# A change to a kernel

A Trainium2 kernel in raw Bass. Each change is traced through the code before it is run; then its result is given, and at the end why.

## The inputs

From the reference program:

~~~python
kernel_name = 'mk_flamingo_gated_d2_seqx_r8_f4e8b2'
~~~

The reference program's inputs, by name, type and shape:

~~~text
x: float32 [4, 256, 256]
ctx_2048: float32 [4, 256, 256]
mask_BxS2_bk0: bool [4, 256]
g_xattn: float32 [2]
g_ffn: float32 [2]
L0_ffn_gate_w: float32 [256, 8]
L0_ffn_w1: float32 [8, 256, 896]
L0_ffn_w2: float32 [8, 896, 256]
L0_ffn_w3: float32 [8, 256, 896]
L1_xattn_norm_w: float32 [256]
L1_xattn_wq: float32 [256, 256]
L1_xattn_wk: float32 [256, 256]
L1_xattn_wv: float32 [256, 256]
L1_xattn_wo: float32 [256, 256]
L1_xattn_wg: float32 [256, 256]
L1_ffn_A: float32 [64, 16, 256]
L1_ffn_B: float32 [64, 256, 16]
L1_ffn_W: float32 [256, 256]
L1_ffn_bias: float32 [256]
~~~

## The kernel

This version passes the check below. Parts that the changes do not touch are left out, as marked.

~~~python
from contextlib import ExitStack
import concourse.bass as bass
from concourse import mybir
from concourse.alu_op_type import AluOpType as ALU
ACT = mybir.ActivationFunctionType
F32 = mybir.dt.float32
F32R = mybir.dt.float32r
BF16 = mybir.dt.bfloat16
I32 = mybir.dt.int32
U32 = mybir.dt.uint32
U8 = mybir.dt.uint8
AX_X = mybir.AxisListType.X
RMAX = bass.bass_isa.ReduceOp.max
P = 128
B, S, D = 4, 256, 256
T = B * S // P
TB = S // P
KD = D // P
FP8_MAX, ACT_EPS, W_EPS = 448.0, 1e-4, 1e-6
LN_EPS, RMS_EPS = 1e-5, 1e-6
E_N, M_F, TOPK = 8, 896, 2
MH = M_F // 2
JF = M_F // P
# ... lines 24 to 26 left out
NOV = 12
NSTEP = E_N * JF
# ... lines 29 to 37 stand in the diff
X2_BANK = [6, 2]
X3_BANK, Q_BANK = [0, 2, 0], [4, 6, 2]
WE = 2 * KD * M_F + JF * D
WP = WE // W_PIECES
RAW, SLOTS_T = 3, 4
SLOT0 = len(range(0, E_N, RAW))
ROWS0 = 16 * len(PIECES) * len(range(0, E_N, 2))
BANK = 512
NH, HD = 16, 16
# ... lines 47 to 65 stand in the diff
    out = a["out"]
    ctx = ExitStack()
    with ctx:
# ... lines 69 to 72 left out
        def dram(name, shape, dt=F32):
            return nc.dram_tensor(name, shape, dt, kind="Internal").ap()
        X = sb("X", [P, T, D])
        W_at = nc.sbuf_base
        W = sb("W", [P, E_N * WE])
        SCR_at = nc.sbuf_base
        SCR = sb("SCR", [P, 4608])
        assert SCR_at == W_at + 4 * E_N * WE and nc.sbuf_base == SCR_at + 4 * 4608
        def float32r(name, at, n):
            return nc.alloc_sbuf_tensor_at(name, [P, n], F32R, offset=W_at + 4 * at)
        ident = sb("ident", [P, P])
        ident_bf = sb("ident_bf", [P, P], BF16)
# ... lines 85 to 97 left out
        psum = [PS[:, i * BANK:(i + 1) * BANK] for i in range(8)]
        psbf = [x.bitcast(BF16) for x in psum]
        at = [0]
        def small(n):
            at[0] += n
            assert at[0] <= SM.shape[1]
            return SM[:, at[0] - n:at[0]]
# ... lines 105 to 137 left out
        late = [(RAW + 1) * WE]
# ... lines 139 to 151 left out
        def early(n):
            late[0] += n
            assert late[0] <= E_N * WE
            return W[:, late[0] - n:late[0]]
        ctx_rows, xn, xs, mag, cs = (early(T * D) for _ in range(5))
        kv_raw = early(2 * KD * D).rearrange("p (w t d) -> p w t d", w=2, t=KD)
# ... lines 158 to 164 stand in the diff
            post[where][0] += n
            assert post[where][0] <= post[where][1]
            return post[where][0] - n
        def room(where, n):
            at = room_at(where, n)
# ... lines 170 to 177 stand in the diff
        wo_wide_room = room("last", KD * NH * 32)
        wo_wide = wo_wide_room.rearrange("p (t h w) -> p t h w", t=KD, h=NH)
# ... lines 180 to 194 stand in the diff
        spread = room("last", NC * P).rearrange("p (c m) -> p c m", c=NC)
# ... lines 196 to 211 stand in the diff
        x4T_whole = [wo_wide_room[:, i * D:(i + 1) * D].rearrange("p (k s) -> p k s", k=KD) for i in range(2)]
        vecs2, picked, u_s, uT_whole_flat = (f_room((1 + i) * AR, AR) for i in range(4))
        uT_flat, uT_lo_flat = (float32r(name, f_at + i * AR, AR) for name, i in (("uT_high", 5), ("uT_low", 6)))
        uT, uT_whole, uT_lo = (x.rearrange("p (j s) -> p j s", j=JA) for x in (uT_flat, uT_whole_flat, uT_lo_flat))
        norm2 = f_room(7 * AR, NA)
# ... lines 217 to 225 stand in the diff
        from_rows = lambda x: x.rearrange("p (a r) -> p a r", r=NR)
        prep_dst = [by_row(aT[:, n // 2, :])[:, (n % 2) * HALF:(n % 2 + 1) * HALF, :] for n in range(4)]
        prep_lo = [by_row(aT_lo[:, n // 2, :])[:, (n % 2) * HALF:(n % 2 + 1) * HALF, :] for n in range(4)]
        prep_view = [from_rows] * 4 + [lambda x: x] * 5
        prep_src.append([w_raw[:, o, k * P:(k + 1) * P] for k in range(KD) for o in range(KD)])
# ... lines 231 to 234 left out
        prep_scale = [1.0] * 5 + [1.0 / RTOP ** 2] * 4
        prep_dst += [bT[:, 2 * n:2 * n + 2, :].rearrange("p j d -> p (j d)") for n in range(JA // 2)]
        nw = small(KD)
        rms = small(T)
# ... lines 239 to 252 stand in the diff
        qxT = SCR[:, 2048:3072].bitcast(BF16).rearrange("p (k t) -> p k t", k=KD)
        qcT = SCR[:, 3072:4096].bitcast(BF16).rearrange("p (k t) -> p k t", k=KD)
        xnT = xs.rearrange("p (k t) -> p k t", k=KD)
        gate_w = SCR[:, 4096:4096 + KD * E_N].rearrange("p (k e) -> p k e", k=KD)
# ... lines 257 to 268 left out
        go = SCR[:, 512:512 + M_F]
        ho = SCR[:, 1408:1408 + M_F]
        hoT = SCR[:, 2304:2304 + M_F].rearrange("p (j s) -> p j s", j=JF)
        yo = SCR[:, 3200:3200 + D]
# ... lines 273 to 282 stand in the diff
        s_w = [sem(f"expert_landed_in_slot{i}") for i in range(RAW)]
        s_const = sem("constants_made")
# ... lines 285 to 305 left out
        s_scc = sem("ctx_scaled")
# ... lines 307 to 328 left out
        s_kvT, s_kvTc = sem("kv_transposed"), sem("kv_transposes_copied")
        s_kv, s_kvc = sem("kv_products_done"), sem("kv_products_copied")
        s_kpart = sem("key_parts_made")
        s_maskrow = sem("mask_row_made")
        s_kvst, s_kpst = sem("values_and_rows_stored"), sem("key_parts_stored")
        s_prew = sem("layer1_weights_landed")
        s_ffw = sem("ffn1_weights_landed")
        s_kp = sem("keys_packed")
# ... lines 337 to 341 left out
        s_q, s_qh, s_qp = sem("q_done"), sem("q_high_done"), sem("q_parts_done")
        s_qst, s_qpk = ([sem(f"{x}{h}") for h in range(2)] for x in ("q_parts_stored", "q_packed"))
# ... lines 344 to 352 left out
        s_S, s_mx = sem("scores_done"), sem("score_max_done")
        s_nm, s_nmp, s_nmc, s_nmd = sem("max_parts_done"), sem("max_transposed"), sem("max_copied"), sem("max_rows_landed")
# ... lines 355 to 357 left out
        chain, chain2, chain4 = (sem(x) for x in ("max_part_steps", "normalise_steps", "route_steps"))
# ... lines 359 to 362 left out
        s_alone = sem("waits_that_stand_alone")
# ... lines 364 to 366 left out
        def _(sp):
# ... lines 368 to 371 left out
            sp.dma_start(gates[:, 0:2], a["g_xattn"].unsqueeze(0).to_broadcast([P, 2])).then_inc(s_g, 16)
            sp.dma_start(gates[:, 2:4], a["g_ffn"].unsqueeze(0).to_broadcast([P, 2])).then_inc(s_g, 16)
# ... lines 374 to 376 left out
            sp.dma_start(mask_u8, a["mask_BxS2_bk0"].rearrange("b s -> (b s)").unsqueeze(0)).then_inc(s_mask, 16)
            sp.dma_start(nw, a["L1_xattn_norm_w"].rearrange("(k p) -> p k", p=P), allow_slow_non_contiguous=True).then_inc(s_mask, 16)
            sp.dma_start(bias_row[0:1, :], a["L1_ffn_bias"].unsqueeze(0)).then_inc(s_mask, 16)
# ... lines 380 to 398 left out
            sp.dma_start(ROW_d[0:1, :], mask_row).then_inc(s_kvst, 16)
            sp.dma_start(ROW_d[1:2, :], one_row).then_inc(s_kvst, 16)
            for e in range(RAW, E_N):
# ... lines 402 to 415 stand in the diff
            sp.dma_start(v_rows.rearrange("p (t d) -> p t d", d=D), V_d.rearrange("(t p) d -> p t d", p=P)).then_inc(s_vr, 16)
            sp.wait_ge(s_eid, 1)
            n_over = sp.value_load(over_i[0:1, 0:1], min_val=0, max_val=NOV)
            with sp.If(0 < n_over):
                with sp.Fori(0, NOV) as i:
                    with sp.If(i < n_over):
# ... lines 422 to 424 left out
                        for n, w in enumerate(("L0_ffn_w1", "L0_ffn_w3")):
                            sp.dma_start(W[:, n * h:(n + 1) * h].rearrange("p (k f) -> p k f", k=KD),
                                         a[w][bass.ds(e, 1)].rearrange("o (k p) f -> p (o k) f", p=P)).then_inc(s_w[0], 16)
                        sp.dma_start(W[:, 2 * h:WE].rearrange("p (j d) -> p j d", j=JF),
                                     a["L0_ffn_w2"][bass.ds(e, 1)].rearrange("o (j p) d -> p (o j) d", p=P)).then_inc(s_w[0], 16)
                sp.sem_inc(s_alone, 1)
            sp.wait_ge(s_moe, 1)
            sp.wait_ge(s_last, 1)
# ... lines 433 to 452 stand in the diff
            for j in range(KD):
                sp.dma_start(b_raw[:, j, :].rearrange("p (a r) -> p a r", r=NR),
# ... lines 455 to 457 left out
            def store(t):
                sp.wait_ge(s_fin, t + 1)
                sp.dma_start(out.rearrange("b s d -> (b s) d")[bass.ds(t * P, P), :], X[:, bass.ds(t, 1), :].rearrange("p t d -> p (t d)")).then_inc(s_out, 16)
# ... lines 461 to 464 left out
        def _(pool):
            steps = [0]
            def link(ins):
                steps[0] += 1
                ins.then_inc(s_poolc, 1)
                pool.wait_ge(s_poolc, steps[0])
# ... lines 471 to 507 left out
            def gate_parts():
# ... lines 509 to 511 left out
                for j in range(3):
                    last = nc.gpsimd.tensor_copy(values[:, :, 2 + j], gate_rest)
                    if j < 2:
                        link(last)
                        link(nc.gpsimd.tensor_tensor(gate_rest, gate_rest, values[:, :, 2 + j], ALU.subtract))
                last.then_inc(s_gv, 1)
# ... lines 518 to 533 stand in the diff
                for c, (first, n) in enumerate(PIECES):
                    col = column(e, c)
                    nc.gpsimd.indirect_dma_start(xg[e % 2][0:n, c, :], None, XN_d[:, :],
                                                 bass.IndirectOffsetOnAxis(ap=tok_i[0:n, col:col + 1], axis=0)).then_inc(s_rows[e % 2], 16)
            def add(e):
                if e:
                    pool.wait_ge(s_sc, 16 * len(PIECES) * e)
                for c, (first, n) in enumerate(PIECES):
                    col = column(e, c)
                    pool.wait_ge(s_ys, len(PIECES) * e + c + 1)
                    nc.gpsimd.indirect_dma_start(ACC_d[:, :], bass.IndirectOffsetOnAxis(ap=sc_i[0:n, col:col + 1], axis=0),
                                                 ys[e % 2][0:n, c, :], None, compute_op=ALU.add).then_inc(s_sc, 16)
            def widen_values(b):
                nc.gpsimd.tensor_copy(v_wide[:, :, :, 0:HD],
# ... lines 548 to 554 stand in the diff
                heads = spread.rearrange("p c (h w) -> p c h w", w=32)
                nc.gpsimd.affine_select(out=heads, in_=heads, compare_op=ALU.not_equal, fill=1.0,
# ... lines 557 to 560 left out
                nc.gpsimd.tensor_copy(wo_wide[:, :, :, 0:HD], l1_raw[:, 2, :, :].rearrange("p t (h d) -> p t h d", d=HD)).then_inc(s_wop, 1)
# ... lines 562 to 582 left out
            with pool.If(0 < n_over):
                pool.wait_ge(s_tab, 2)
                pool.sem_inc(s_ov_tiles, 1)
                with pool.Fori(0, NOV) as i:
                    with pool.If(i < n_over):
                        nc.gpsimd.tensor_copy(idx_col, tok_i[:, bass.ds(i + NCOL, 1)]).then_inc(s_ov_index, 1)
                        nc.gpsimd.tensor_copy(sc_col, sc_i[:, bass.ds(i + NCOL, 1)]).then_inc(s_ov_index, 1)
                        pool.wait_ge(s_ov_index, 2 * i + 2)
                        pool.sem_inc(s_alone, 1)
                        nc.gpsimd.indirect_dma_start(xo, None, XN_d[:, :], bass.IndirectOffsetOnAxis(ap=idx_col, axis=0)).then_inc(s_rows[0], 16)
                        pool.wait_ge(s_ys, i + NCOL + 1)
                        pool.sem_inc(s_alone, 1)
# ... lines 595 to 597 left out
                        pool.sem_inc(s_ov_tiles, 1)
                pool.sem_inc(s_alone, 1)
            pool.sem_inc(s_last, 1)
# ... lines 601 to 608 left out
            def x4T_low(t, u):
                pool.wait_ge(s_fTc, t + 1)
                nc.gpsimd.tensor_tensor(x4T_lo[u], x4T_whole[u], x4T[u].bitcast(F32), ALU.subtract).then_inc(s_xlo, 1)
            def routed(t, u):
# ... lines 613 to 615 left out
                nc.gpsimd.tensor_tensor(u_s.rearrange("p (a r) -> p a r", r=NR), bc(routes[u], NR),
                                        v_sum[u].unsqueeze(1).to_broadcast([P, NA, NR]), ALU.mult).then_inc(s_u, 1)
            def uT_low(t):
                for h in range(2):
                    pool.wait_ge(s_uTw, 2 * t + h + 1)
                    half = slice(4 * h, 4 * h + 4)
                    nc.gpsimd.tensor_tensor(uT_lo[:, half, :], uT_whole[:, half, :], uT[:, half, :].bitcast(F32), ALU.subtract).then_inc(s_ulo, 1)
# ... lines 623 to 642 left out
        def _(act):
# ... lines 644 to 647 left out
            act.wait_ge(s_kvT, 1)
            for n in range(2):
                nc.scalar.activation(kv_wT[:, n, :, :], psum[n].rearrange("p (k c) -> p k c", k=KD), ACT.Copy).then_inc(s_kvTc, 1)
            act.wait_ge(s_kvT, 2)
            for n in range(4):
                nc.scalar.activation(ctxT[:, n // 2, (n % 2) * BANK:(n % 2 + 1) * BANK], psum[2 + n], ACT.Copy).then_inc(s_kvTc, 1)
            act.wait_ge(s_scc, 1)
            for n in range(NB):
                last = nc.scalar.activation(cs[:, n * P:(n + 1) * P], ctx_rows[:, n * P:(n + 1) * P], ACT.Copy, scale=qs_c[:, n:n + 1])
            last.then_inc(s_scc, 1)
            for n, bank in enumerate((0, 1, 6, 7)):
                act.wait_ge(s_kv, n + 1)
                nc.scalar.activation(k32[:, n * BANK:(n + 1) * BANK], psum[bank], ACT.Copy).then_inc(s_kvc, 1)
            def split_high(e, n):
# ... lines 662 to 667 left out
                part = slice(n * WP, (n + 1) * WP)
                nc.scalar.activation(w_hi[e % 2][:, part], wt(e)[:, part], ACT.Copy).then_inc(s_whi, 1)
            act.wait_ge(s_tr, 1)
            for k in range(KD):
                nc.scalar.activation(qxT[:, k, :], psbf[4 + k][:, 0:T * P], ACT.Copy).then_inc(s_trc, 1)
# ... lines 673 to 775 left out
            for i, tiles in enumerate(CHUNKS):
                at, n = tiles[0] * P, len(tiles) * P
# ... lines 778 to 865 left out
        def _(v):
            steps = [0]
            def link(ins):
                steps[0] += 1
                ins.then_inc(s_v, 1)
                v.wait_ge(s_v, steps[0])
# ... lines 872 to 946 left out
            for t in range(T):
                v.wait_ge(s_blk, t + 1)
                for n in range(TB):
                    part = slice(t * D + n * P, t * D + (n + 1) * P)
# ... lines 951 to 966 left out
            def split_low(e, n):
                v.wait_ge(s_whi, W_PIECES * e + n + 1)
                part = slice(n * WP, (n + 1) * WP)
# ... lines 970 to 1019 left out
            nc.vector.tensor_tensor(oh_lane, lane_no_bf.unsqueeze(1).to_broadcast([P, N2, P]), bc(lane_bf, P), ALU.is_equal).then_inc(s_oh, 1)
# ... lines 1021 to 1024 left out
            def list_tokens(tab, part, link):
                link(nc.vector.tensor_copy(tok_f[:, part], tab[:, 0, :]))
                link(nc.vector.scalar_tensor_tensor(tok_f[:, part], tab[:, 1, :], float(P), tok_f[:, part], ALU.mult, ALU.add))
                nc.vector.tensor_scalar(tok_i[:, part], tok_f[:, part], -1.0, 0.0, ALU.add, ALU.max).then_inc(s_tok, 1)
# ... lines 1029 to 1037 left out
            list_gates(psum[7][:, 0:3 * NCOL].rearrange("p (a i) -> p a i", a=3), slice(0, NCOL), link).then_inc(s_tab, 1)
# ... lines 1039 to 1049 left out
            def x_low(e):
                v.wait_ge(s_xhi, e + 1)
                nc.vector.tensor_tensor(xT_lo[e % 2], banks(6), xT_hi[e % 2].bitcast(F32), ALU.subtract).then_inc(s_xlo2, 1)
# ... lines 1053 to 1056 left out
            def h_low(n):
                v.wait_ge(s_hhi, n + 1)
                nc.vector.tensor_tensor(hT_lo[:, n % SLOTS_T, :], h_s[n % 2], hT_hi[:, n % SLOTS_T, :].bitcast(F32), ALU.subtract).then_inc(s_hlo, 1)
# ... lines 1060 to 1078 left out
            with v.If(0 < n_over):
# ... lines 1080 to 1100 left out
                list_gates(tab_ov[:, 2:5, :], slice(NCOL, NALL), link_over).then_inc(s_tab, 1)
# ... lines 1102 to 1111 left out
                v.sem_inc(s_alone, 1)
# ... lines 1113 to 1133 left out
            for tiles in CHUNKS[1:]:
                normalise(x3n, tiles).then_inc(s_x3n, 1)
# ... lines 1136 to 1170 stand in the diff
                v.wait_ge(chain2, b + 1)
                nc.vector.reciprocal(inv[0:NH, :], inv_raw[0:NH, :]).then_inc(s_r, 1)
            def apply_inverses(b, g, u):
                v.wait_ge(s_rp, 2 * b + g + 1)
                half = attn[u][:, 2 * g:2 * g + 2, :].rearrange("p c l -> p (c l)")
                nc.vector.tensor_tensor(half, half, psum[7], ALU.mult).then_inc(s_an, 1)
            def gate_out(b):
# ... lines 1178 to 1180 left out
                nc.vector.scalar_tensor_tensor(o_tmp, psum[7], tg[:, 1:2], gate_s[:, bass.ds(b * TB * D, TB * D)], ALU.mult, ALU.mult).then_inc(s_og, 1)
            def map_weights(n):
# ... lines 1183 to 1185 left out
                nc.vector.scalar_tensor_tensor(prep_lo[n], prep_view[n](psum[n % 2]), prep_scale[n], prep_dst[n].bitcast(F32), ALU.mult, ALU.subtract).then_inc(s_prepc, 1)
            def norm_tile(t, u):
                if not isinstance(t, int) or t >= 2:
                    v.wait_ge(s_fT, t - 1)
                nc.vector.tensor_scalar(x4n[u], X[:, bass.ds(t, 1), :].rearrange("p t d -> p (t d)"), mean_of(t), rstd[:, bass.ds(t, 1)],
                                        ALU.subtract, ALU.mult).then_inc(s_xf, 1)
            def mean_of(t):
                return mv[:, bass.ds(t, 1), 0:1].rearrange("p t o -> p (t o)")
# ... lines 1194 to 1214 stand in the diff
                        gate_out(b - 1)
                    if not ahead and hp == 1:
                        v.wait_ge(s_oe, B // 2)
                        variances(EARLY)
                    if not ahead and hp == 4:
# ... lines 1220 to 1231 stand in the diff
            for n in range(len(prep_dst) - 2, len(prep_dst)):
                map_weights(n)
# ... lines 1234 to 1237 left out
            def route(t, u):
                k = [0]
                def step(ins):
# ... lines 1241 to 1243 left out
                    v.sem_inc(s_alone, 1)
                v.wait_ge(s_sq, t + 1)
                nc.vector.tensor_reduce(norm2, vecs2.rearrange("p (a r) -> p a r", r=NR), AX_X, ALU.add).then_inc(s_ar, 1)
                v.wait_ge(s_ar, t + 1)
                v.sem_inc(s_alone, 1)
# ... lines 1249 to 1255 left out
                nc.vector.tensor_tensor(picked.rearrange("p (r a) -> p r a", a=NA), vec.rearrange("p (r a) -> p r a", a=NA),
                                        routes[u].unsqueeze(1).to_broadcast([P, NR, NA]), ALU.mult).then_inc(s_pk, 1)
                v.wait_ge(s_pk, t + 1)
                nc.vector.tensor_reduce(v_sum[u], picked.rearrange("p (r a) -> p r a", a=NA), AX_X, ALU.add).then_inc(s_vs, 1)
                v.wait_ge(s_vs, t + 1)
                v.sem_inc(s_alone, 1)
# ... lines 1262 to 1288 left out
        def _(pe):
# ... lines 1290 to 1295 left out
            last.then_inc(s_kvT, 1)
# ... lines 1297 to 1301 left out
            last.then_inc(s_kvT, 1)
# ... lines 1303 to 1431 left out
            with pe.If(0 < n_over):
# ... lines 1433 to 1435 left out
                with pe.Fori(0, NOV) as i:
                    with pe.If(i < n_over):
                        pe.wait_ge(s_rows[0], 16 * i + ROWS0 + 16)
                        pe.sem_inc(s_alone, 1)
# ... lines 1440 to 1460 left out
                pe.sem_inc(s_alone, 1)
            pe.wait_ge(s_ys, NCOL)
            pe.sem_inc(s_moe, 1)
# ... lines 1464 to 1470 left out
            for i, tiles in enumerate(CHUNKS):
                at, n = tiles[0] * P, len(tiles) * P
# ... lines 1473 to 1483 left out
            def gate(t):
                for k in range(KD):
                    last = nc.tensor.matmul(psum[4 + t // 2][:, (t % 2) * D:(t % 2 + 1) * D], x3T[:, k, t * P:(t + 1) * P], qg_wT[:, 1, k, :],
# ... lines 1487 to 1519 stand in the diff
                if c == 0:
                    pe.wait_ge(s_vw, b + 1)
                if not isinstance(b, int) or b * 4 + c >= 1:
                    pe.wait_ge(s_A, b * 4 + c)
                for m in range(TB):
                    for i in range(HC):
                        r = 32 * i
                        last = nc.tensor.matmul(psum[6][r:r + 32, 0:S], v_wide[:, m, c * HC + i, :],
                                                probs[(2 * c + i // 2) % 4][:, i % 2, m, :], start=(m == 0), stop=(m == TB - 1))
                last.then_inc(s_PV, 1)
# ... lines 1530 to 1544 left out
            def out_product(b, u, lt):
                if lt == 0:
                    pe.wait_ge(s_an, 2 * b + 2)
                for c in range(NC):
                    last = nc.tensor.matmul(psum[7][:, lt * D:(lt + 1) * D], attn[u][:, c, lt * P:(lt + 1) * P], wo_wT[:, c, :],
                                            start=(c == 0), stop=(c == NC - 1))
                if lt == TB - 1:
                    last.then_inc(s_O, 1)
            def map_weights(n):
                if n == 0:
                    pe.wait_ge(s_nmc, B)
# ... lines 1556 to 1562 left out
            def transpose_x4(t, u, bank=4, at=0):
                pe.wait_ge(s_xf, t + 1)
                pe.sem_inc(s_alone, 1)
                for k in range(KD):
                    last = nc.tensor.transpose(psum[bank][:, at + k * P:at + (k + 1) * P], x4n[u][:, k * P:(k + 1) * P], ident[:, :])
                last.then_inc(s_fT, 1)
# ... lines 1569 to 1601 stand in the diff
                    for n in range(len(prep_src) - 2, len(prep_src)):
                        map_weights(n)
                    pe.wait_ge(s_prepc, len(prep_src) - 1)
# ... lines 1605 to 1618 stand in the diff
            for c in range(NC):
                for o in range(KD):
                    last = nc.tensor.transpose(psum[2 + c // 2][:, (c % 2) * D + o * P:(c % 2) * D + (o + 1) * P],
                                               wo_wide[:, o, c * HC:(c + 1) * HC, :].rearrange("p h w -> p (h w)"), ident[:, :])
# ... lines 1623 to 1632 stand in the diff
            def vectors(t, u):
                pe.wait_ge(s_fTc, 2 if isinstance(t, int) and t == 0 else t + 1)
                if isinstance(t, int) and t == 0:
# ... lines 1636 to 1640 left out
                for h in range(2):
                    part = slice(h * BANK, (h + 1) * BANK)
# ... lines 1643 to 1646 left out
                for h in range(2):
                    part = slice(h * BANK, (h + 1) * BANK)
# ... lines 1649 to 1733 left out
~~~

## The check

Each version is built for the chip and then run in the instruction-level simulator with its race detector on. The run must end, and the outputs must be finite and agree with the reference within bounds. A version can fail by a data race, a semaphore race, a deadlock, NaN or inf, wrong values, a read of memory that it has not written, or a refusal by the build. The simulator fills memory that was never written with NaN and refuses most reads of bytes that still belong to an earlier tile.

## Change 1, to the kernel above

~~~diff
--- before.py
+++ after.py
@@ -29,9 +29,7 @@
 LAG = 2
 TABS = 5
 W_PIECES = 6
-AHEAD = 8
-UNITS = [([8, 9], [10]), ([11, 12, 13], []), ([14, 15], []), ([], []), ([0], [1]), ([2, 3], []), ([4, 5], []), ([6, 7], [])]
-LAST_UNITS = 2
+AHEAD = 4
 EARLY, REST = range(T // 2), range(T // 2, T)
 FIRST, OTHERS = range(TB), range(TB, T)
 CHUNKS = [range(0, 2), range(2, 4), range(4, 8)]
@@ -47,19 +45,20 @@
 ATT_SCALE = HD ** -0.5
 HC = 4
 NC = NH // HC
-Q_PART = (0, 0, 1, 1, 0, 2)
-K_PART = (0, 1, 0, 1, 2, 0)
-ROWS_QK = 6 * HD
-ROWS_S, ROWS_ST = ROWS_QK + 1, ROWS_QK + 4
+NP = NH // 2
+Q_PART = (0, 0, 1)
+K_PART = (0, 1, 0)
+ROWS_QK = 3 * HD
+ROWS_S, ROWS_ST = ROWS_QK + 1, ROWS_QK + 3
+ROW_HALF = P // 2
 MASKED, NO_KEY = -1e30, 1e29
 NA, NR, RTOP = 64, 16, 4
 AR = NA * NR
 JA = AR // P
 def column(e, c):
     return 2 * e + c if c < 2 else 2 * E_N + e
-def unit_batch(b, hp):
-    first = UNITS[hp][0]
-    return b + 1 if first and first[0] >= AHEAD else min(B, b + 2)
+def pair_ahead(b, hp):
+    return (b + 1, AHEAD + hp) if hp < NP - AHEAD else (b + 2, hp - AHEAD)
 def bc(ap, n):
     return ap.unsqueeze(2).to_broadcast([ap.shape[0], ap.shape[1], n])
 def flamingo(nc, a):
@@ -158,7 +157,10 @@
         kv_wT = early(2 * KD * D).rearrange("p (w k c) -> p w k c", w=2, k=KD)
         ctxT = early(KD * B * S).rearrange("p (k t) -> p k t", k=KD)
         k32 = early(KD * B * S)
-        k_parts = early(3 * KD * B * S // 2).bitcast(BF16).rearrange("p (j n) -> p j n", j=3)
+        k_low = float32r("k_low", late[0] - KD * B * S, KD * B * S)
+        early(KD * B * S)
+        k_high = float32r("k_high", late[0] - KD * B * S, KD * B * S)
+        k_halves = W[:, late[0] - 2 * KD * B * S:late[0]].rearrange("p (x c t) -> p x c t", x=2, c=KD)
         v32 = early(T * D)
         post = {"slots": [0, (RAW - 1) * WE], "last": [(RAW - 1) * WE, RAW * WE], "highs": [RAW * WE, m_next[0]], "beside": [m_next[0], E_N * WE]}
         def room_at(where, n):
@@ -170,8 +172,10 @@
             return W[:, at:at + n]
         def room_r(where, name, n):
             return float32r(name, room_at(where, n), n)
-        q_parts_room = room("highs", 3 * KD * B * S // 2)
-        q_parts = q_parts_room.bitcast(BF16).rearrange("p (j n) -> p j n", j=3)
+        q_at = post["highs"][0]
+        q_parts_room = room("highs", 2 * KD * B * S)
+        q_halves = q_parts_room.rearrange("p (j c t) -> p j c t", j=2, c=KD)
+        q_parts = float32r("q_parts", q_at, 2 * KD * B * S).rearrange("p (j n) -> p j n", j=2)
         l1_raw_room = room("last", 3 * KD * D)
         x4_r = float32r("x4T_parts", post["last"][0] - 4 * D, 4 * D)
         l1_raw = l1_raw_room.rearrange("p (w t d) -> p w t d", w=3, t=KD)
@@ -180,15 +184,19 @@
         qg_wT = room("highs", 2 * KD * D).rearrange("p (w k c) -> p w k c", w=2, k=KD)
         wo_wT = room("highs", NC * D).rearrange("p (c n) -> p c n", c=NC)
         f_at = post["slots"][0]
-        Qp = room("slots", NH * B * S // 2).bitcast(BF16).rearrange("p (h t) -> p h t", h=NH)
-        Kp = room("beside", NH * B * S // 2).bitcast(BF16).rearrange("p (h t) -> p h t", h=NH)
+        Qp_room = room("slots", NP * B * S)
+        Qp = float32r("q_packed", f_at, NP * B * S).rearrange("p (h t) -> p h t", h=NP)
+        k_at = post["beside"][0]
+        Kp_room = room("beside", NP * B * S)
+        Kp = float32r("k_packed", k_at, NP * B * S).rearrange("p (h t) -> p h t", h=NP)
+        def rows_of(x, i, first, end):
+            return x[i * ROW_HALF + first:i * ROW_HALF + end, :].rearrange("p (h t) -> p h t", h=NP)
         v_wide = room("beside", TB * NH * 32).rearrange("p (m h w) -> p m h w", m=TB, h=NH)
         v_rows = room("last", T * D)
         bT_lo = float32r("bT_low", post["last"][0] - T * D, T * D).rearrange("p (j d) -> p j d", j=JA)
         probs_w = room("highs", 4 * 1024)
         wT_lo = float32r("wT_low", E_N * WE + 2 * T * D, KD * D).rearrange("p (k n) -> p k n", k=KD)
         probs = [probs_w[:, i * 1024:(i + 1) * 1024].rearrange("p (g m l) -> p g m l", g=2, m=TB) for i in range(4)]
-        q_rest = [probs_w[:, 2048 + i * BANK:2048 + (i + 1) * BANK] for i in range(2)]
         gate_s = room("slots", T * D)
         misc_room = room_r("beside", "bias_parts", 2 * D + P)
         inv_raw, inv = room("slots", S), room("last", S)
@@ -196,16 +204,16 @@
         o_tmp = room("highs", TB * D)
         a_raw = room("highs", JA * D).rearrange("p (j d) -> p j d", j=JA)
         b_raw = q_parts_room[:, 0:KD * AR].rearrange("p (j n) -> p j n", j=KD)
-        w_raw = room("highs", KD * D).rearrange("p (t d) -> p t d", t=KD)
+        w_raw = q_parts_room[:, KD * AR:KD * AR + KD * D].rearrange("p (t d) -> p t d", t=KD)
         aT = room_r("highs", "aT_high", KD * AR).rearrange("p (k n) -> p k n", k=KD)
         bT = room_r("highs", "bT_high", JA * D).rearrange("p (j d) -> p j d", j=JA)
-        wT = room_r("highs", "wT_high", KD * D).rearrange("p (k n) -> p k n", k=KD)
+        wT = float32r("wT_high", q_at + KD * AR + KD * D, KD * D).rearrange("p (k n) -> p k n", k=KD)
         x3n = SCR[:, 0:T * D]
         attn = [SCR[:, i * NC * S:(i + 1) * NC * S].rearrange("p (c l) -> p c l", c=NC) for i in range(2)]
         assert 2 * NC * S <= T * D
         x3T = SCR[:, T * D:2 * T * D].rearrange("p (k t) -> p k t", k=KD)
         def f_room(at, n):
-            return Qp.rearrange("p h t -> p (h t)").bitcast(F32)[:, at:at + n]
+            return Qp_room[:, at:at + n]
         x4n = [l1_raw_room[:, i * D:(i + 1) * D] for i in range(2)]
         x4T, x4T_lo = ([x4_r[:, (2 * n + i) * D:(2 * n + i + 1) * D].rearrange("p (k s) -> p k s", k=KD) for i in range(2)]
                        for n in range(2))
@@ -217,9 +225,11 @@
         f_top, unrouted = f_room(7 * AR + 64, 8), f_room(7 * AR + 256, NA)
         routes = [f_room(7 * AR + 96 + i * NA, NA) for i in range(2)]
         v_sum = [f_room(7 * AR + 224 + i * NR, NR) for i in range(2)]
+        mT_rows = SCR[0:NH, 2 * T * D:2 * T * D + 2 * S].rearrange("p (j l) -> p j l", j=2)
+        mT = float32r("max_rows", E_N * WE + 2 * T * D, 2 * S).rearrange("p (j l) -> p j l", j=2)
         aT_lo = float32r("aT_low", E_N * WE + T * D, KD * AR).rearrange("p (k n) -> p k n", k=KD)
         bias_parts, ones_part = misc_room[:, 0:2 * D], misc_room[:, 2 * D:2 * D + P]
-        assert AR == B * S and 7 * AR + 256 + NA * RTOP <= NH * B * S // 2
+        assert AR == B * S and 7 * AR + 256 + NA * RTOP <= NP * B * S
         prep_src = [[a_raw[:, (n % 2) * 4 + j, (n // 2) * P:(n // 2 + 1) * P] for j in range(4)] for n in range(4)]
         HALF = NA // 2
         by_row = lambda x: x.rearrange("p (r a) -> p a r", a=NA)
@@ -239,14 +249,12 @@
         root_spare = small(1)
         mx = small(TB * NH).rearrange("p (t h) -> p t h", t=TB)
         mneg = small(TB * NH).rearrange("p (t h) -> p t h", t=TB)
-        mparts = small(TB * 3 * NH // 2).bitcast(BF16).rearrange("p (t j h) -> p t j h", t=TB, j=3)
-        mT = small(S // 2).bitcast(BF16)
         bias_row = small(D)
         mask_u8 = small(B * S // 4).bitcast(U8)[0:1, :]
         mag_c = v32
         kv_raw_flat = kv_raw.rearrange("p w t d -> p (w t d)")
-        mask_row = kv_raw_flat[0:1, 0:B * S // 2].bitcast(BF16)
-        one_row = kv_raw_flat[0:1, B * S // 2:B * S].bitcast(BF16)
+        mask_row = kv_raw_flat[0:1, 0:B * S]
+        one_row = ctx_rows[0:1, 0:B * S]
         ones_row = small(P)
         qx_bf = SCR[:, 0:1024].bitcast(BF16)
         qc_bf = SCR[:, 1024:2048].bitcast(BF16)
@@ -273,10 +281,10 @@
         def banks(i):
             return PS[:, i * BANK:(i + 2) * BANK].rearrange("p (k n) -> p k n", k=KD)[:, :, 0:CAP]
         XN_d = dram("xn_rows", [B * S, D])
-        KP_d = dram("key_parts", [3, D, B * S], BF16)
-        QP_d = dram("query_parts", [3, D, B * S], BF16)
+        KP_d = dram("key_parts", [2, D, B * S])
+        QP_d = dram("query_parts", [2, D, B * S])
         V_d = dram("values", [B * S, D])
-        ROW_d = dram("mask_and_one_rows", [2, B * S], BF16)
+        ROW_d = dram("mask_and_one_rows", [2, B * S])
         ACC_d = dram("residual_rows", [B * S + len(PIECES) * P, D])
         s_xh = sem("x_second_half_landed")
         s_x, s_c, s_g, s_gw = sem("x_landed"), sem("ctx_landed"), sem("gates_landed"), sem("gate_w_landed")
@@ -402,14 +410,16 @@
                 sp.wait_ge(s_dn, JF * (e - RAW + 1))
                 load_expert(e)
             sp.wait_ge(s_kpart, KD)
-            sp.dma_start(KP_d.rearrange("j (c p) t -> p (j c) t", p=P),
-                         k_parts.rearrange("p j (c t) -> p (j c) t", c=KD)).then_inc(s_kpst, 16)
-            sp.wait_ge(s_kpst, 16)
+            for j, x in enumerate((1, 0)):
+                sp.dma_start(KP_d[j].rearrange("(c p) t -> p c t", p=P), k_halves[:, x]).then_inc(s_kpst, 16)
+            sp.wait_ge(s_kpst, 32)
             sp.wait_ge(s_kvst, 48)
             for n, j in enumerate(K_PART):
-                sp.dma_start(Kp[n * HD:(n + 1) * HD, :, :], KP_d[j].rearrange("(h d) t -> d h t", d=HD)).then_inc(s_kp, 16)
-            sp.dma_start(Kp[ROWS_QK:ROWS_S, :, :], ROW_d[0:1, :].unsqueeze(1).to_broadcast([1, NH, B * S])).then_inc(s_kp, 16)
-            sp.dma_start(Kp[ROWS_S:ROWS_ST, :, :], ROW_d[1:2, :].unsqueeze(1).to_broadcast([3, NH, B * S])).then_inc(s_kp, 16)
+                for i in range(2):
+                    sp.dma_start(rows_of(Kp_room, i, n * HD, (n + 1) * HD), KP_d[j].rearrange("(h i d) t -> i d h t", i=2, d=HD)[i]).then_inc(s_kp, 16)
+            for i in range(2):
+                sp.dma_start(rows_of(Kp_room, i, ROWS_QK, ROWS_S), ROW_d[0:1, :].unsqueeze(1).to_broadcast([1, NP, B * S])).then_inc(s_kp, 16)
+                sp.dma_start(rows_of(Kp_room, i, ROWS_S, ROWS_ST), ROW_d[1:2, :].unsqueeze(1).to_broadcast([2, NP, B * S])).then_inc(s_kp, 16)
             sp.wait_ge(s_dn, JF * (E_N - 2))
             for n, w in enumerate(("L1_xattn_wq", "L1_xattn_wg", "L1_xattn_wo")):
                 sp.dma_start(l1_raw[:, n, :, :], a[w].rearrange("(t p) d -> p t d", p=P)).then_inc(s_prew, 16)
@@ -433,20 +443,23 @@
             for i, tiles in enumerate(CHUNKS):
                 t0, t1 = tiles[0], tiles[-1] + 1
                 sp.dma_start(X[:, t0:t1, :], ACC_d[t0 * P:t1 * P, :].rearrange("(t p) d -> p t d", p=P)).then_inc(s_x2[i], 16)
-            sp.dma_start(Qp[ROWS_QK:ROWS_S, :, :], ROW_d[1:2, :].unsqueeze(1).to_broadcast([1, NH, B * S])).then_inc(s_kp, 16)
+            for i in range(2):
+                sp.dma_start(rows_of(Qp_room, i, ROWS_QK, ROWS_S), ROW_d[1:2, :].unsqueeze(1).to_broadcast([1, NP, B * S])).then_inc(s_kp, 16)
             for h, (tiles, made) in enumerate(((FIRST, 2), (OTHERS, 6))):
                 part = slice(tiles[0] * P, (tiles[-1] + 1) * P)
                 sp.wait_ge(s_qp, made)
-                for j in range(3):
-                    sp.dma_start(QP_d[j].rearrange("(c p) t -> p c t", p=P)[:, :, part],
-                                 q_parts[:, j, :].rearrange("p (c t) -> p c t", c=KD)[:, :, part]).then_inc(s_qst[h], 16)
-                sp.wait_ge(s_qst[h], 48)
+                for j in range(2):
+                    sp.dma_start(QP_d[j].rearrange("(c p) t -> p c t", p=P)[:, :, part], q_halves[:, j, :, part]).then_inc(s_qst[h], 16)
+                sp.wait_ge(s_qst[h], 32)
                 for n, j in enumerate(Q_PART):
-                    sp.dma_start(Qp[n * HD:(n + 1) * HD, :, part], QP_d[j].rearrange("(h d) t -> d h t", d=HD)[:, :, part]).then_inc(s_qpk[h], 16)
+                    for i in range(2):
+                        sp.dma_start(rows_of(Qp_room, i, n * HD, (n + 1) * HD)[:, :, part],
+                                     QP_d[j].rearrange("(h i d) t -> i d h t", i=2, d=HD)[i][:, :, part]).then_inc(s_qpk[h], 16)
             def max_rows(b):
                 sp.wait_ge(s_nmc, b + 1)
-                for j in range(3):
-                    sp.dma_start(Qp[ROWS_S + j:ROWS_S + j + 1, :, bass.ds(b * S, S)], mT[j * NH:(j + 1) * NH, :]).then_inc(s_nmd, 16)
+                for j in range(2):
+                    for i in range(2):
+                        sp.dma_start(rows_of(Qp_room, i, ROWS_S + j, ROWS_S + j + 1)[:, :, bass.ds(b * S, S)], mT_rows[i * NP:(i + 1) * NP, j, :]).then_inc(s_nmd, 16)
             max_rows(0)
             sp.dma_start(a_raw, a["L1_ffn_A"].rearrange("a r d -> (a r) d").rearrange("(j p) d -> p j d", p=P)).then_inc(s_ffw, 16)
             sp.dma_start(w_raw, a["L1_ffn_W"].rearrange("(t p) d -> p t d", p=P)).then_inc(s_ffw, 16)
@@ -518,16 +531,16 @@
             nc.gpsimd.memset(ones_row[0:1, :], 1.0)
             pool.wait_ge(s_mask, 48)
             pool.wait_ge(s_kvTc, 2)
+            pool.wait_ge(s_kvT, 2)
+            pool.wait_ge(s_scc, 2)
             nc.gpsimd.memset(one_row, 1.0)
             nc.gpsimd.tensor_scalar(mask_row, mask_u8, -MASKED, MASKED, ALU.mult, ALU.add).then_inc(s_maskrow, 1)
             gate_parts()
             def key_parts(c):
                 half = slice(c * B * S, (c + 1) * B * S)
                 pool.wait_ge(s_kvc, 2 * c + 2)
-                link(nc.gpsimd.tensor_copy(k_parts[:, 0, half], k32[:, half]))
-                link(nc.gpsimd.tensor_tensor(k32[:, half], k32[:, half], k_parts[:, 0, half], ALU.subtract))
-                link(nc.gpsimd.tensor_copy(k_parts[:, 1, half], k32[:, half]))
-                nc.gpsimd.tensor_tensor(k_parts[:, 2, half], k32[:, half], k_parts[:, 1, half], ALU.subtract).then_inc(s_kpart, 1)
+                link(nc.gpsimd.tensor_copy(k_high[:, half], k32[:, half]))
+                nc.gpsimd.tensor_tensor(k_low[:, half], k32[:, half], k_high[:, half].bitcast(F32), ALU.subtract).then_inc(s_kpart, 1)
             def fetch(e):
                 if e >= 2:
                     pool.wait_ge(s_xTp, e - 1)
@@ -548,7 +561,7 @@
                                       v_rows[:, bass.ds(b * TB * D, TB * D)].rearrange("p (m h d) -> p m h d", m=TB, d=HD)).then_inc(s_vw, 1)
             def prepare():
                 pool.wait_ge(s_dn, JF * (E_N - 2))
-                pool.wait_ge(s_kpst, 16)
+                pool.wait_ge(s_kpst, 32)
                 pool.wait_ge(s_kvst, 48)
                 nc.gpsimd.memset(inv, 0.0)
                 link(nc.gpsimd.memset(spread, 0.0))
@@ -1136,35 +1149,27 @@
             for i, tiles in enumerate(CHUNKS):
                 at, n = tiles[0] * P, len(tiles) * P
                 for c in range(KD):
-                    part, rest = slice(c * B * S + at, c * B * S + at + n), q_rest[c][:, 0:n]
+                    part = slice(c * B * S + at, c * B * S + at + n)
                     v.wait_ge(s_qh, 2 * i + c + 1)
-                    link(nc.vector.scalar_tensor_tensor(rest, psum[Q_BANK[i] + c][:, 0:n], ATT_SCALE, q_parts[:, 0, part], ALU.mult, ALU.subtract))
-                    link(nc.vector.tensor_copy(q_parts[:, 1, part], rest))
-                    nc.vector.tensor_tensor(q_parts[:, 2, part], rest, q_parts[:, 1, part], ALU.subtract).then_inc(s_qp, 1)
+                    nc.vector.scalar_tensor_tensor(q_parts[:, 1, part], psum[Q_BANK[i] + c][:, 0:n], ATT_SCALE, q_parts[:, 0, part].bitcast(F32),
+                                                   ALU.mult, ALU.subtract).then_inc(s_qp, 1)
             nc.vector.tensor_copy(ones_part[0:1, :], ones_row[0:1, :])
             link(nc.vector.tensor_copy(bias_parts[0:1, 0:D], bias_row[0:1, :]))
             nc.vector.tensor_tensor(bias_parts[0:1, D:2 * D], bias_row[0:1, :], bias_parts[0:1, 0:D].bitcast(F32), ALU.subtract).then_inc(s_biasr, 1)
-            def max_unit(b, n):
-                v.wait_ge(s_S, b * 16 + n + 1)
-                lt, hp = n % TB, n // TB
-                nc.vector.tensor_reduce(mx[:, lt, 2 * hp:2 * hp + 2], psum[n % 2].rearrange("p (g m) -> p g m", g=2), AX_X, ALU.max).then_inc(s_mx, 1)
+            def max_pair(b, hp):
+                for i in range(2):
+                    v.wait_ge(s_S, b * 16 + 2 * hp + i + 1)
+                    nc.vector.tensor_reduce(mx[:, :, i * NP + hp], psum[i].rearrange("p (t m) -> p t m", t=TB), AX_X, ALU.max).then_inc(s_mx, 1)
             def max_parts(b):
-                c = b * 4
                 v.wait_ge(s_mx, b * 16 + 16)
-                nc.vector.tensor_scalar(mneg, mx, -1.0, NO_KEY, ALU.mult, ALU.min).then_inc(chain, 1)
-                v.wait_ge(chain, c + 1)
-                nc.vector.tensor_copy(mparts[:, :, 0, :], mneg).then_inc(chain, 1)
-                v.wait_ge(chain, c + 2)
-                nc.vector.tensor_tensor(mneg, mneg, mparts[:, :, 0, :], ALU.subtract).then_inc(chain, 1)
-                v.wait_ge(chain, c + 3)
-                nc.vector.tensor_copy(mparts[:, :, 1, :], mneg).then_inc(chain, 1)
-                v.wait_ge(chain, c + 4)
-                nc.vector.tensor_tensor(mparts[:, :, 2, :], mneg, mparts[:, :, 1, :], ALU.subtract).then_inc(s_nm, 1)
+                nc.vector.tensor_scalar(mneg, mx, -1.0, NO_KEY, ALU.mult, ALU.min).then_inc(s_nm, 1)
             def max_copy(b):
                 v.wait_ge(s_nmp, b + 1)
-                if not isinstance(b, int) or b:
-                    v.wait_ge(s_nmd, 48 * b)
-                nc.vector.tensor_copy(mT[0:3 * NH, :], psbf[0][0:3 * NH, 0:S]).then_inc(s_nmc, 1)
+                if b:
+                    v.wait_ge(s_nmd, 64 * b)
+                nc.vector.tensor_copy(mT[0:NH, 0, :], psum[0][0:NH, 0:S]).then_inc(chain, 1)
+                v.wait_ge(chain, b + 1)
+                nc.vector.tensor_tensor(mT[0:NH, 1, :], psum[0][0:NH, 0:S], mT[0:NH, 0, :].bitcast(F32), ALU.subtract).then_inc(s_nmc, 1)
             def invert_sums(b):
                 v.wait_ge(s_D0, b + 1)
                 nc.vector.tensor_scalar(inv_raw[0:NH, :], psum[7][0:NH, 0:S], 1.0 / -MASKED, None, ALU.max).then_inc(chain2, 1)
@@ -1194,21 +1199,16 @@
             def attention(b, u):
                 ahead = b + 1 < B
                 for hp in range(8):
-                    ub, (first, second) = unit_batch(b, hp), UNITS[hp]
-                    if ub == B:
-                        first, second = [], []
                     if b and hp in (2, 3):
                         apply_inverses(b - 1, hp - 2, 1 - u)
-                    for n in first:
-                        max_unit(ub, n)
+                    if ahead and hp == AHEAD:
+                        max_copy(b + 1)
+                    if pair_ahead(b, hp)[0] < B:
+                        max_pair(*pair_ahead(b, hp))
                     if b and hp == 0:
                         invert_sums(b - 1)
-                    for n in second:
-                        max_unit(ub, n)
-                    if ahead and hp == LAST_UNITS:
+                    if ahead and hp == AHEAD - 1:
                         max_parts(b + 1)
-                    if ahead and hp == LAST_UNITS + 1:
-                        max_copy(b + 1)
                     if not ahead and hp < len(prep_dst) - 2:
                         map_weights(hp)
                     if b and hp == 5:
@@ -1220,12 +1220,12 @@
                         invert_std(8, EARLY)
                         norm_tile(0, 0)
                         norm_tile(1, 1)
-            for n in range(16):
-                max_unit(0, n)
+            for hp in range(NP):
+                max_pair(0, hp)
             max_parts(0)
             max_copy(0)
-            for n in range(AHEAD):
-                max_unit(1, n)
+            for hp in range(AHEAD):
+                max_pair(1, hp)
             v.wait_ge(s_spread, 1)
             for b in range(B):
                 attention(b, b % 2)
@@ -1487,33 +1487,34 @@
                                             start=(k == 0), stop=(k == KD - 1))
                 if t % 2:
                     last.then_inc(s_gt, 1)
-            def scores(b, n):
-                g = b * 16 + n
-                lt, hp = n % TB, n // TB
-                if not isinstance(g, int) or g >= 2:
-                    pe.wait_ge(s_mx, g - 1)
-                if n == 0 and (not isinstance(b, int) or b):
-                    pe.wait_ge(s_nmc, b)
-                for i in range(2):
-                    h = 2 * hp + i
-                    last = nc.tensor.matmul(psum[n % 2][:, i * S:(i + 1) * S], Qp[0:ROWS_S, h, bass.ds(b * S + lt * P, P)],
-                                            Kp[0:ROWS_S, h, bass.ds(b * S, S)], start=True, stop=True)
-                last.then_inc(s_S, 1)
+            def scores(b, hp):
+                g = b * 16 + 2 * hp
+                for lt in range(TB):
+                    for i in range(2):
+                        if lt == 0:
+                            if g >= 2:
+                                pe.wait_ge(s_mx, g - 1 + i)
+                            if hp == 0 and i == 0 and b:
+                                pe.wait_ge(s_nmc, b)
+                        rows = slice(i * ROW_HALF, i * ROW_HALF + ROWS_S)
+                        last = nc.tensor.matmul(psum[i][:, lt * S:(lt + 1) * S], Qp[rows, hp, b * S + lt * P:b * S + (lt + 1) * P],
+                                                Kp[rows, hp, b * S:(b + 1) * S], start=True, stop=True)
+                        if lt == TB - 1:
+                            last.then_inc(s_S, 1)
             def max_transposes(b):
                 pe.wait_ge(s_nm, b + 1)
-                pe.sem_inc(s_alone, 1)
                 for lt in range(TB):
-                    last = nc.tensor.transpose(psbf[0][0:3 * NH, lt * P:(lt + 1) * P], mparts[:, lt, :, :].rearrange("p j h -> p (j h)"), ident_bf[:, :])
+                    last = nc.tensor.transpose(psum[0][0:NH, lt * P:(lt + 1) * P], mneg[:, lt, :], ident[:, :])
                 last.then_inc(s_nmp, 1)
             def scores_T(b, hp):
                 g = b * 8 + hp
-                if not isinstance(g, int) or g >= 2:
+                if g >= 2:
                     pe.wait_ge(s_pt, g - 1)
-                for i in range(2):
-                    h = 2 * hp + i
-                    for m in range(TB):
-                        last = nc.tensor.matmul(psum[2 + 2 * (hp % 2) + i][:, m * S:(m + 1) * S], Kp[0:ROWS_ST, h, bass.ds(b * S + m * P, P)],
-                                                Qp[0:ROWS_ST, h, bass.ds(b * S, S)], start=True, stop=True)
+                for m in range(TB):
+                    for i in range(2):
+                        rows = slice(i * ROW_HALF, i * ROW_HALF + ROWS_ST)
+                        last = nc.tensor.matmul(psum[2 + 2 * (hp % 2) + i][:, m * S:(m + 1) * S], Kp[rows, hp, b * S + m * P:b * S + (m + 1) * P],
+                                                Qp[rows, hp, b * S:(b + 1) * S], start=True, stop=True)
                 last.then_inc(s_ST, 1)
             def pv(b, c):
                 pe.wait_ge(s_pt, b * 8 + 2 * c + 2)
@@ -1569,33 +1570,23 @@
             def attention(b, u):
                 ahead = b + 1 < B
                 for hp in range(8):
-                    ub, (first, second) = unit_batch(b, hp), UNITS[hp]
-                    if ub == B:
-                        first, second = [], []
                     if hp == 0:
-                        for n in first:
-                            scores(ub, n)
                         if b:
                             gather_sums(b - 1, 1 - u)
-                        for n in second:
-                            scores(ub, n)
-                        pe.wait_ge(s_nmd, 48 * (b + 1))
+                        pe.wait_ge(s_nmd, 64 * (b + 1))
                     scores_T(b, hp)
                     if b and hp in (2, 3):
                         inverse_rows(b - 1, hp - 2)
-                    if hp:
-                        if hp % 2 == 0:
-                            pv(b, hp // 2 - 1)
-                        if b and hp == 4:
-                            out_product(b - 1, 1 - u, 0)
-                        for n in first:
-                            scores(ub, n)
-                        if b and hp == 4:
-                            out_product(b - 1, 1 - u, 1)
-                        for n in second:
-                            scores(ub, n)
-                    if ahead and hp == LAST_UNITS + 1:
+                    if hp and hp % 2 == 0:
+                        pv(b, hp // 2 - 1)
+                    if b and hp == 4:
+                        out_product(b - 1, 1 - u, 0)
+                    if ahead and hp == AHEAD:
                         max_transposes(b + 1)
+                    if b and hp == 4:
+                        out_product(b - 1, 1 - u, 1)
+                    if pair_ahead(b, hp)[0] < B:
+                        scores(*pair_ahead(b, hp))
                     if not ahead and hp < len(prep_src) - 2:
                         map_weights(hp)
                 if not ahead:
@@ -1605,14 +1596,13 @@
                     transpose_x4(0, 0, 1, 0)
                     transpose_x4(1, 1, 1, D)
                 pv(b, 3)
-            pe.wait_ge(s_kp, 16 * 9)
-            pe.wait_ge(s_qpk[0], 16 * 6)
-            for n in range(16):
-                scores(0, n)
-                if n % 2:
-                    if n == 1:
-                        pe.wait_ge(s_qp, 4)
-                    gate(n // 2)
+            pe.wait_ge(s_kp, 16 * (2 * len(K_PART) + 6))
+            pe.wait_ge(s_qpk[0], 16 * 2 * len(Q_PART))
+            for hp in range(NP):
+                scores(0, hp)
+                if hp == 0:
+                    pe.wait_ge(s_qp, 4)
+                gate(hp)
             max_transposes(0)
             pe.wait_ge(s_qp, 6)
             pe.wait_ge(s_wop, 1)
@@ -1623,10 +1613,10 @@
             last.then_inc(s_l1T, 1)
             pe.wait_ge(s_gtc, 4)
             pe.wait_ge(s_l1Tc, 4)
-            pe.wait_ge(s_qpk[1], 16 * 6)
+            pe.wait_ge(s_qpk[1], 16 * 2 * len(Q_PART))
             pe.wait_ge(s_spread, 1)
-            for n in range(AHEAD):
-                scores(1, n)
+            for hp in range(AHEAD):
+                scores(1, hp)
             for b in range(B):
                 attention(b, b % 2)
             gather_sums(B - 1, 1)
~~~

### Trace

**1. Hunks, in order.**
- Constants: `AHEAD = 4` pairs, `NP = 8`, parts `(0,0,1)`/`(0,1,0)`, `ROWS_QK = 48`, `ROWS_S = 49`, `ROWS_ST = 51`, `ROW_HALF = 64`; `UNITS` becomes `pair_ahead`.
- Key buffers: `k_low`, `k_high`, `k_halves` replace `k_parts` in W.
- Query, packed and aliased buffers: `q_parts`, `Qp`, `Kp` become float32r views; `q_rest` goes; `w_raw`, `wT` move into the q room.
- `mT` moves to SCR 4096..4607; `mask_row`, `one_row` become fp32, the latter in `ctx_rows`.
- DRAM `KP_d`, `QP_d`, `ROW_d`: fp32, two parts.
- sp: packing per row half; `s_kpst` 32, `s_qst` 32, `s_nmd` 64 per batch.
- pool: two extra waits, a shorter `key_parts`.
- vector: one-op query residual, `max_pair`, new `max_parts` and `max_copy`.
- PE: paired `scores` and `scores_T` on two row halves, new order in `attention`.

**2. Key halves.** `k32 = early(2048)`, then `k_low` is placed at `late[0] - 2048`, which is k32 itself. A second `early` makes room for `k_high`. `k_halves` is therefore x=0 low, x=1 high. Does the alias lose data? `link(tensor_copy(k_high, k32))` finishes first, then `k_low = k32 - k_high` is an elementwise update at equal addresses. `enumerate((1, 0))` gives KP_d[0]=high, KP_d[1]=low, so K_PART reads high, low, high against Q high, high, low. The products are hh, hl, lh, as a split should give.

**3. Packing.** `"(h i d) t -> i d h t"` with i=2, d=16 sends head 2h+i to row half i, column h. Rows 0..47 hold parts, 48 the mask (Q: ones), 49..50 ones (Q: max parts). Half 1 is rows 64..114. `scores` takes 49 rows, `scores_T` 51, so rows 51..63 are never read. The `s_kp` count is 6 part DMAs, 4 K row DMAs and 2 Q row DMAs: 12, and the wait is `16 * (2 * 3 + 6)` = 192. `s_qpk[h]`: 6 DMAs, wait 96. These agree.

**4. Are the DMAs legal?** The Trainium skill's DMA page makes a float32r destination a cast, which only GpSimd may issue. The sp DMAs use `Kp_room`, `Qp_room`, `k_halves`, `q_halves`, `mT_rows`, all fp32 views, so no cast arises. High and low values were already rounded by compute writes to float32r tensors. The mask is 0 or about -1e30 and tolerates rounding; 1.0 is exact. Whether a builder insists on a rounding producer for a matmul operand behind such an alias is not stated in the skill; it remains a residual risk.

**5. Space.** The highs gain 4096-3072 = 1024 words and lose `w_raw` and `wT`, 512 each: net zero. Qp and Kp stay 8192 words. With WE = 5376, the printed early allocations lose 1024 words from the key parts. In the q room `b_raw` is 0..2047, `w_raw` 2048..2559, `wT` 2560..3071, inside 4096. Can `w_raw` land over live query data? sp waits `s_qst[h] >= 32` for both halves before `max_rows(0)` and only then loads `w_raw`; each `s_qst` wait follows `s_qp`, so vector reads and writes are over too.

**6. mT over SCR.** `wT_lo` is also at 2*T*D = 4096, 512 words, exactly mT's range. Could `map_weights(4)` overwrite mT while `max_rows(3)` reads it? PE waits `s_nmd >= 256` at b=3, hp=0, before its own map product 4 at hp=4; the vector write consumes that product. Closed transitively. `gate_w` shared the start of this range; it belongs to routing, and mT is written after the expert phase. Any other occupants would be in lines left out.

**7. one_row in ctx_rows.** Readers printed or named: the transposes behind `s_kvT` 2, and act's scaling ending in the second `s_scc`. Pool now waits for both before the memset. Act reaches that increment after its `s_kvTc` copies, with no pool wait printed on that path. `mask_row` fills 1024 words, all of kv_raw, whose transposes are covered by `s_kvTc >= 2`. The memset comes before the mask write on Pool, so the single `s_maskrow` increment on the mask write covers both.

**8. scores and max_pair.** For g = 16b+2hp, i=0 waits `s_mx >= g-1` and i=1 waits `>= g`. Trip hp=1, b=0: 1 and 2, the two reductions of pair 0. Trip b=1, hp=0: 15 and 16, plus `s_nmc >= 1`. Trip b=3, hp=7: g=62, 61 and 62. Vector waits `16b+2hp+i+1`, met by the i-th final matmul; matmuls complete in program order, so lt=0 of that bank is done as well. Could two row tiles meet in one bank? Half 0 writes only bank 0, half 1 only bank 1; `scores_T` uses 2/3 or 4/5 likewise. The forbidden case, the two halves' row tiles in one bank at the same time, does not occur. Row starts 0 and 64 are legal tile positions and 51 rows fit in 64.

**9. Max order.** `mx[:, :, i*NP+hp]` transposes to row i*8+hp, and `mT_rows[i*8:(i+1)*8]` goes to half i, columns hp: matching heads. `max_copy`: `chain` rises once per batch, waited as b+1. The subtraction has one PSUM input. Reuse of mT waits `s_nmd >= 64*b`, four DMAs per batch. mneg is rewritten only after `max_copy` saw `s_nmp`, so the PE read is past. For a fully masked row the clamp at 1e29 leaves -9e29, and exp gives zero.

**10. Schedule for deadlock.** b=0: PE hp 0..3 runs `scores_T`, then pairs (1,4)..(1,7); vector reduces the same pairs. Vector hp=3 does `max_parts(1)` after pair 7; PE hp=4 transposes, then `scores(2,0)` waits `s_nmc >= 2`; vector hp=4 does `max_copy(1)` before `max_pair(2,0)`. For b=1, hp=2: `inverse_rows` precedes the next scores and vector's `apply_inverses` precedes its pair; `invert_sums` ran at hp=0 after pair 4, whose scores need only pair 3. b=2, hp>=4: batch 4, skipped on both sides. b=3: nothing ahead, and the map products wait `s_nmc >= 4`, met in b=2. No cycle appears.

**11. Query residual and gates.** One op reads PSUM and q_parts[0] after `s_qh`; `s_qp` rises six times, matching waits 2, 4, 6. Gate banks 4..7 are written after `s_qp >= 4`, which frees the first two chunks' banks; chunk 2 uses 2 and 3. Act's write of `q_parts[:, 0, part]` is in lines left out, but the shape keeps its j and n axes.

**12. Weighing.** Nothing printed breaks. The riskiest new access is mT sharing bytes with `wT_lo`, closed by `pe.wait_ge(s_nmd, 64 * (b + 1))`. The remaining doubts are float32r operands filled through fp32 aliases, which would be a build refusal, and hidden readers of `ctx_rows` or SCR, which would be a race. The forecast is a pass.

Verdict before the run: it passes the check (chance of passing: 77 in 100).

### Result

The version read memory that it had not written, or went out of bounds.

~~~text
RuntimeError: Attempt to read data for sbuf tensor W (id: 7) accessed memory that's potentially conflicting with
  - k_high_61 (line 81, 
~~~

## Trying a fix

The message, cut after `k_high_61 (line 81,`, names `W` as the tensor read and `k_high` as the owner of the bytes. Pool writes `k_high` through its own float32r tensor. After `s_kpart`, sp's first key-part DMA has j=0, x=1 and reads `k_halves[:, 1]`, a slice of `W` over exactly those bytes. The change's `k_halves = W[...]` line sets it off: an equal address and a finished write do not make `W` the tensor that holds them. A repair must write and read each value through one tensor, using bitcasts for fp32 DMAs. Likely the same slip stands in `q_halves` and `mT_rows`, and in reverse where sp fills `Kp_room` and `Qp_room` through `W` and PE reads `Kp` and `Qp`. Views taken at the definitions cure all of these without moving a byte.

~~~diff
--- before.py
+++ after.py
@@ -161,5 +161,5 @@
         early(KD * B * S)
         k_high = float32r("k_high", late[0] - KD * B * S, KD * B * S)
-        k_halves = W[:, late[0] - 2 * KD * B * S:late[0]].rearrange("p (x c t) -> p x c t", x=2, c=KD)
+        k_halves = [x[:, :].bitcast(F32).rearrange("p (c t) -> p c t", c=KD) for x in (k_low, k_high)]
         v32 = early(T * D)
         post = {"slots": [0, (RAW - 1) * WE], "last": [(RAW - 1) * WE, RAW * WE], "highs": [RAW * WE, m_next[0]], "beside": [m_next[0], E_N * WE]}
@@ -175,6 +175,7 @@
         q_at = post["highs"][0]
         q_parts_room = room("highs", 2 * KD * B * S)
-        q_halves = q_parts_room.rearrange("p (j c t) -> p j c t", j=2, c=KD)
-        q_parts = float32r("q_parts", q_at, 2 * KD * B * S).rearrange("p (j n) -> p j n", j=2)
+        q_parts_r = float32r("q_parts", q_at, 2 * KD * B * S)
+        q_halves = q_parts_r[:, :].bitcast(F32).rearrange("p (j c t) -> p j c t", j=2, c=KD)
+        q_parts = q_parts_r.rearrange("p (j n) -> p j n", j=2)
         l1_raw_room = room("last", 3 * KD * D)
         x4_r = float32r("x4T_parts", post["last"][0] - 4 * D, 4 * D)
@@ -185,9 +186,13 @@
         wo_wT = room("highs", NC * D).rearrange("p (c n) -> p c n", c=NC)
         f_at = post["slots"][0]
-        Qp_room = room("slots", NP * B * S)
-        Qp = float32r("q_packed", f_at, NP * B * S).rearrange("p (h t) -> p h t", h=NP)
+        f_space = room("slots", NP * B * S)
+        Qp_r = float32r("q_packed", f_at, NP * B * S)
+        Qp_room = Qp_r[:, :].bitcast(F32)
+        Qp = Qp_r.rearrange("p (h t) -> p h t", h=NP)
         k_at = post["beside"][0]
-        Kp_room = room("beside", NP * B * S)
-        Kp = float32r("k_packed", k_at, NP * B * S).rearrange("p (h t) -> p h t", h=NP)
+        room("beside", NP * B * S)
+        Kp_r = float32r("k_packed", k_at, NP * B * S)
+        Kp_room = Kp_r[:, :].bitcast(F32)
+        Kp = Kp_r.rearrange("p (h t) -> p h t", h=NP)
         def rows_of(x, i, first, end):
             return x[i * ROW_HALF + first:i * ROW_HALF + end, :].rearrange("p (h t) -> p h t", h=NP)
@@ -214,5 +219,5 @@
         x3T = SCR[:, T * D:2 * T * D].rearrange("p (k t) -> p k t", k=KD)
         def f_room(at, n):
-            return Qp_room[:, at:at + n]
+            return f_space[:, at:at + n]
         x4n = [l1_raw_room[:, i * D:(i + 1) * D] for i in range(2)]
         x4T, x4T_lo = ([x4_r[:, (2 * n + i) * D:(2 * n + i + 1) * D].rearrange("p (k s) -> p k s", k=KD) for i in range(2)]
@@ -226,6 +231,6 @@
         routes = [f_room(7 * AR + 96 + i * NA, NA) for i in range(2)]
         v_sum = [f_room(7 * AR + 224 + i * NR, NR) for i in range(2)]
-        mT_rows = SCR[0:NH, 2 * T * D:2 * T * D + 2 * S].rearrange("p (j l) -> p j l", j=2)
         mT = float32r("max_rows", E_N * WE + 2 * T * D, 2 * S).rearrange("p (j l) -> p j l", j=2)
+        mT_rows = mT[0:NH, :, :].bitcast(F32)
         aT_lo = float32r("aT_low", E_N * WE + T * D, KD * AR).rearrange("p (k n) -> p k n", k=KD)
         bias_parts, ones_part = misc_room[:, 0:2 * D], misc_room[:, 2 * D:2 * D + P]
@@ -412,5 +417,5 @@
             sp.wait_ge(s_kpart, KD)
             for j, x in enumerate((1, 0)):
-                sp.dma_start(KP_d[j].rearrange("(c p) t -> p c t", p=P), k_halves[:, x]).then_inc(s_kpst, 16)
+                sp.dma_start(KP_d[j].rearrange("(c p) t -> p c t", p=P), k_halves[x]).then_inc(s_kpst, 16)
             sp.wait_ge(s_kpst, 32)
             sp.wait_ge(s_kvst, 48)
~~~

Every value of the key, query and maximum parts and of both packed operands is now written and read through one tensor, so the named refusal goes. Addresses, semaphore counts and room totals stay. `f_space` keeps the last phase's scratch in `W`. The new risk is the build: matmul operands in `Kp` and `Qp` are now visibly written by fp32 DMAs, which it may refuse as unrounded. A race or a wrong value hidden by the early stop is possible too. Chance of passing: 57 in 100.

The patched version passed the check.

The pass confirms that the mixture of `W` and float32r names was the fault, and that this build accepts fp32 DMAs into `Kp` and `Qp`. The patch only quiets the check: the same bytes are moved and computed at the same addresses in the same order, and no part of the change is given up. That every query part is written through `q_parts` rests partly on act's write, which stands in lines left out. No run tested the hunks for `q_halves`, `Kp_room`, `Qp_room` and `mT_rows` alone, so their need is not proven. The patched version was not run on a chip.

## Why change 1 failed

The deciding rule comes from the message and the check's text: for most reads, bytes last written through one allocation may not be read through another that overlaps it. In the passing kernel `k_parts` was a bitcast view of `W` itself, so writer and reader shared one tensor.

The Trainium skill's DMA page describes a descriptor as moving N bytes from one address to another. On a chip this store, ordered by `s_kpart`, should read the intended bytes; the objection is the checker's.

The trace in hindsight. Step 2 is right about the data and the order of the parts, but it stopped at "Does the alias lose data?" and did not ask through which tensor `k_halves` reads what `k_high` wrote. Step 4 then relied on the fp32 views `Kp_room`, `Qp_room`, `k_halves`, `q_halves`, `mT_rows` because they avoid a cast. That no cast arises is true, and the bitcasts of the patched version keep it so, but these views belonged to `W` and `SCR`, not to the float32r tensors on the other side.

Step 12 saw "float32r operands filled through fp32 aliases" but expected a build refusal, and left the simulator's ownership check untested. Its "Nothing printed breaks" was false, and it named `mT` over `wT_lo` as the riskiest access when the printed `k_halves` store already mixed two tensors.

The printed code showed it. `float32r` calls `alloc_sbuf_tensor_at`, a new tensor, while the code kept from the passing kernel reads such tensors as `x4T[u].bitcast(F32)` and `uT[:, half, :].bitcast(F32)`, and in the lines printed never through `W`. The check's text states that most reads of bytes that still belong to an earlier tile are refused.

The recounted waits (192 for `s_kp`, 96 for `s_qpk`, 64 per batch for `s_nmd`) and the row-half arithmetic hold.

To carry over. When a change lays a separately allocated tensor over another's bytes, check that each read uses the tensor that last wrote them, or a bitcast of it. Matching addresses and semaphores do not satisfy this simulator.
